# A change to a kernel

A Trainium2 kernel in raw Bass. Each change is traced through the code before it is run; then its result is given, and at the end why.

## The inputs

From the reference program:

~~~python
kernel_name = 'mk_seq_preln_d2_jaxref_r4_ba83b3'
~~~

The reference program's inputs, by name, type and shape:

~~~text
L0_attn_x: float32 [8, 512, 256]
L0_attn_Wq: float32 [256, 256]
L0_attn_Aq: float32 [256, 8]
L0_attn_Bq: float32 [8, 256]
L0_attn_Wk: float32 [256, 256]
L0_attn_Ak: float32 [256, 8]
L0_attn_Bk: float32 [8, 256]
L0_attn_Wv: float32 [256, 256]
L0_attn_Av: float32 [256, 8]
L0_attn_Bv: float32 [8, 256]
L0_attn_Wp: float32 [256, 256]
L0_ffn_gate_w: float32 [8, 256]
L0_ffn_gate_bank: float32 [8, 256, 512]
L0_ffn_up_bank: float32 [8, 256, 512]
L0_ffn_down_bank: float32 [8, 512, 256]
L1_attn_W_in: float32 [3072, 256]
L1_attn_b_in: float32 [3072]
L1_attn_W_out: float32 [256, 1024]
L1_attn_b_out: float32 [256]
L1_ffn_w_gate: float32 [704, 256]
L1_ffn_w_up: float32 [704, 256]
L1_ffn_w_down: float32 [256, 704]
~~~

## The kernel

This version passes the check below. Parts that the changes do not touch are left out, as marked.

~~~python
from contextlib import ExitStack
import math
import numpy as np
import concourse.bass as bass
from concourse import mybir
from concourse.alu_op_type import AluOpType as ALU
ACT = mybir.ActivationFunctionType
AX = mybir.AxisListType
F32, F16, BF16 = mybir.dt.float32, mybir.dt.float16, mybir.dt.bfloat16
I32, U32 = mybir.dt.int32, mybir.dt.uint32
P = 128
B, T, D = 8, 512, 256
N_TOK = B * T
N_TILES = N_TOK // P
QT = T // P
C = D // P
HEADS = 16
GROUP_TILES = ((0, 1), (2,), (3,))
GROUP_COLS = [sum((i + 1) * P for i in g) for g in GROUP_TILES]
GROUPS = len(GROUP_TILES) * HEADS
EPS = 1e-5
NEG = -1.0e30
DH0 = D // HEADS
TERMS0 = 6 * DH0
K0 = TERMS0 + 6
DH1 = 64
W1_SCALE = 64.0
V_SCALE = 16.0
E, H0 = 8, 512
W_SCALE = 16.0
SLOTS = N_TOK // P + E - 1
RAW_RING = 2
L1_PARTS = (SLOTS - 7) // 2
GU_LEN, DN_LEN = 2 * D // P * H0, H0 // P * D
# ... lines 35 to 41 stand in the diff
DVE_ORDER = ("OMNWL", "OLWMN")
LAG_PH, LAG_PL = 3, 4
class Tally:
    def __init__(self, per):
        self.per, self.n, self.trip = per, 0, None
    def add(self, k=1):
        self.n += k
    def enter(self, trip):
        self.trip, self.mark = trip, self.n
    def leave(self, trips):
        assert self.n - self.mark == self.per, (self.n - self.mark, self.per)
        self.n, self.trip = self.mark + self.per * trips, None
    def value(self, back=0):
        v = self.n - back
        return v if self.trip is None else self.trip * self.per + v
def wait(eng, sem, value):
    if isinstance(value, int) and value <= 0:
        return
    eng.wait_ge(sem, value)
def layernorm_stats(block, stats, s_bn, n_bn, s_st, s_sd):
    mv, sd = stats["mv"], stats["sd"]
    @block.vector
    def _(dve):
        for t in range(N_TILES):
            if n_bn:
                wait(dve, s_bn, n_bn - N_TILES + t + 1)
            dve.bn_aggr(mv[:, t, :], stats["bn"][:, t, :]).then_inc(s_st, 1)
        dve.wait_ge(s_st, N_TILES)
        dve.tensor_scalar(sd[:, :], mv[:, :, 1], EPS, None, ALU.add).then_inc(s_st, 1)
        dve.wait_ge(s_sd, 1)
        dve.reciprocal(stats["rstd"][:, :], sd[:, :]).then_inc(s_sd, 1)
    @block.scalar
    def _(act):
        act.wait_ge(s_st, N_TILES + 1)
        act.activation(sd[:, :], sd[:, :], ACT.Sqrt).then_inc(s_sd, 1)
def attention(block, layer, x_sb, stats, consts, w, sem, sb, banks, aside=None):
    LAG_T, LAG_HI, LAG_LO, LAG_PV, LAG_WA, LAG_WV = LAGS[layer]
    LAG_OUT = LAG_PV + 3
    L1 = layer == 1
    if L1:
        AT_1 = (1, 2, 4, 6, 8, 12, 14, 15, 16, 18, 19, 21)
        AT_XT = (19, 20, 22, 23)
        AT_0 = (24, 26, 28, 30, 33, 34, 36, 38, 39, 40, 42, 43)
        AT_PROJ, YT_LAG = (55, 56, 57, 58), 1
    else:
        AT_1, AT_XT, AT_0 = (4, 8, 11, 14), (20, 22, 25, 26), (29, 32, 35, 38)
        AT_PROJ, YT_LAG = (57, 58, 60, 61), 3
    DH = DH1 if L1 else DH0
    HC = P // DH
    CHUNKS = HEADS // HC
    FILLS = 2 if L1 else 1
    QW = 128 if L1 else K0
    KW = 192 if L1 else K0
    VW = 130 if L1 else 51
    OW = 65 if L1 else 51
    PIECES = 12 if L1 else 4
    S, PT, W, ob = banks[0:2], banks[2:5], banks[5:7], banks[7]
    LOW = F16 if L1 else BF16
    ident_f, ident_b, ident_h, mask = consts["ident_f"], consts["ident_b"], consts["ident_h"], consts["mask"]
    ident_l = ident_h if L1 else ident_b
    q_stage = sb(f"q_stage{layer}", [P, 2, QT, 8, QW], LOW)
    k_stage = sb(f"k_stage{layer}", [P, 2, QT, 8, KW], LOW)
    v_stage = sb(f"v_stage{layer}", [P, 2, QT, 8, VW], LOW)
    stack = sb(f"stack{layer}", [P, 2, (1 + FILLS) * T], LOW)
    xn = sb(f"xn{layer}", [P, 2, D], F32)
    xnT = sb(f"xnT{layer}", [P, 2, C, T] if L1 else [P, C, T], F16 if L1 else F32)
    prob = [sb(f"prob{layer}_{g}", [P, n], F32) for g, n in enumerate(GROUP_COLS)]
    p_hi = [sb(f"p_hi{layer}_{g}", [P, 2, n], F16) for g, n in enumerate(GROUP_COLS)]
    p_lo = [sb(f"p_lo{layer}_{g}", [P, 2, n], F16) for g, n in enumerate(GROUP_COLS)]
    one = sb(f"one{layer}", [P, 1], F32)
    neg_max = sb(f"neg_max{layer}", [P, QT], F32)
    y = sb(f"y{layer}", [P, 2, QT, P], F32)
    yT = sb(f"yT{layer}", [P, CHUNKS, T], F32)
    rsum = sb(f"rsum{layer}", [P, 2 if L1 else 1, QT * (1 if L1 else HC)], F32)
    if L1:
        t_buf = sb("t_buf", [P, 4, 512], F32)
        xn_part = sb("xn_part", [P, 2, 2, D], F16)
        rope_u = sb("rope_u", [P, 2, 8, 64], F32)
        rope_w = sb("rope_w", [P, 8, 64], F32)
        rope_z = sb("rope_z", [P, 2, 8, 64], F32)
# ... lines 122 to 152 left out
    def work(k, last):
        out = []
        nxt = [] if last else [1]
        h, r = divmod(k, 3)
# ... lines 157 to 203 left out
    def _(pe):
# ... lines 205 to 232 left out
        def pv(b, h, g):
# ... lines 234 to 240 left out
            for i in GROUP_TILES[g]:
                o = ob[:, i * OW:(i + 1) * OW]
                for kt in range(i + 1):
                    hi, lo = p_hi[g][:, h % 2, off:off + P], p_lo[g][:, h % 2, off:off + P]
                    off += P
                    v = v_stage[:, h // 8, kt, h % 8, :]
                    a, z = kt == 0, kt == i
# ... lines 248 to 334 left out
        def slot(cur, off, k, last):
            b = cur + off
            for part in PE_ORDER[layer]:
# ... lines 338 to 341 left out
                elif part == "P" and 0 <= k - LAG_PV < GROUPS:
                    pv(b, (k - LAG_PV) // 3, (k - LAG_PV) % 3)
# ... lines 344 to 437 left out
    def _(dve):
# ... lines 439 to 540 left out
        def slot(cur, off, k, last):
            b = cur + off
            h, r = divmod(k - LAG_OUT, 3)
# ... lines 544 to 655 left out
def attention0(block, x_sb, stats, consts, w, sem, sb, banks, lags, at):
    LAG_T, LAG_EV, LAG_PV = lags
    LAG_WA, LAG_WV = 0, 1
    AT_1, AT_XT, AT_0, AT_OT, AT_YT, AT_PROJ = at
    DH, HC = DH0, 8
    CHUNKS, QUADS = HEADS // HC, HEADS // 4
    PIECES = 4
    VW = 32
    KT_COLS = [(QT - kt) * P for kt in range(QT)]
# ... lines 665 to 706 left out
    s_proj = sem("x_updated")
    s_const = sem("stages_prepared")
    s_one = sem("one_ready")
    def work(k, last):
        out = []
        nxt = [] if last else [1]
        h, r = divmod(k, 3)
        if 0 <= k < GROUPS and r == 0:
            out += [("stack", 0, h + 1)] if h + 1 < HEADS else [("stack", 1, 0) for _ in nxt]
        out += [("piece", 0, 1, p) for p, at_ in enumerate(AT_1) if at_ == k]
        for _ in nxt:
            out += [("xT", 1, j) for j, at_ in enumerate(AT_XT) if at_ == k]
            out += [("piece", 1, 0, p) for p, at_ in enumerate(AT_0) if at_ == k]
        out += [("oT", 0, c) for c in range(QUADS) if k == 12 * c + AT_OT]
        out += [("yT", 0, c) for c in range(CHUNKS) if k == 24 * c + 12 + AT_YT]
        out += [("proj", 0, i) for i, at_ in enumerate(AT_PROJ) if at_ == k]
        return out
    assert AT_PROJ[-1] - GROUPS < 12 + AT_YT
    TAIL = AT_PROJ[-1] + 1 + LAG_WV
    FILLS_W = HEADS + 2 * PIECES + QT + QUADS + CHUNKS + QT
    assert FILLS_W % 2 == 0
    class Banks:
        def __init__(self):
            self.bank = 0
            self.t = Tally(FILLS_W - HEADS)
        def next(self, kind):
            self.bank = 1 - self.bank
            if kind != "stack":
                self.t.add()
            return self.bank, self.t.value()
    def run(eng, prologue, slot, tallies, next_batch=lambda: None):
        def batch(b, first, last):
            next_batch()
            for k in range(GROUPS):
                slot(b, 0, k, last)
                if not first and k + GROUPS < TAIL:
                    slot(b, -1, k + GROUPS, False)
        prologue()
        batch(0, True, False)
        with eng.Fori(1, B - 1) as b:
            for t in tallies:
                t.enter(b - 1)
            batch(b, False, False)
        for t in tallies:
            t.leave(B - 2)
        batch(B - 1, False, True)
        for k in range(GROUPS, TAIL):
            slot(B - 1, 0, k, True)
    @block.tensor
    def _(pe):
        work_banks = Banks()
        def scores(b, h, g):
            G = b * GROUPS + 3 * h + g
            if g == 0:
                wait(pe, s_stev[h % 2], b * (HEADS // 2) + h // 2 + 1)
            wait(pe, s_exp, G - 1)
            off = 0
            for i in GROUP_TILES[g]:
                L = (i + 1) * P
                out = S[(3 * h + g) % 2][:, off:off + L]
                pe.matmul(out, stack[0:K0, h % 2, i * P:(i + 1) * P], stack[0:K0, h % 2, T:T + L], start=True, stop=False)
                last = pe.matmul(out[:, L - P:L], ident_b[:, :], mask[:, :], start=False, stop=True)
                off += L
            last.then_inc(s_scores, 1)
        def transpose_probs(b, h, r):
            H = b * HEADS + h
            if r == 0:
                wait(pe, s_exp, 3 * (H + 1))
                wait(pe, s_pta, H)
            else:
                wait(pe, s_ptv, 2 * H - 2 + r)
            for n, (i, kt) in enumerate(T_GROUPS[r]):
                g, off = IN_GROUP[i]
                last = pe.transpose(PT[r][:, n * P:(n + 1) * P],
                                    prob[g][:, h % 2, off + kt * P:off + (kt + 1) * P], ident_f[:, :])
            last.then_inc(s_pt, 1)
        def pv(b, c, part):
            Q = b * QUADS + c
            if part == 0:
                wait(pe, s_oT, Q)
# ... lines 787 to 798 stand in the diff
            b = cur + off
            bank, _ = work_banks.next(kind)
            if taken[bank]:
                s, per, ago, c = taken[bank]
                wait(pe, s, (cur + ago) * per + c)
            out = W[bank][:, :]
            if kind == "stack":
                h, = a
                if h % 8 == 0:
                    wait(pe, s_piece, (2 * b + h // 8 + 1) * PIECES)
                for stage, col in ((q_stage, 0), (k_stage, T)):
                    for j in range(QT):
                        last = pe.transpose(out.bitcast(BF16)[0:K0, col + j * P:col + (j + 1) * P],
                                            stage[:, h // 8, j, h % 8, :], ident_b[:, :])
                last.then_inc(s_st, 1)
                taken[bank] = (s_stev[h % 2], HEADS // 2, off, h // 2 + 1)
                return
            if kind == "xT":
                j, = a
                wait(pe, s_xn, b * QT + j + 1)
                for c in range(C):
                    last = pe.transpose(out[:, c * P:(c + 1) * P], xn[:, j % 2, c * P:(c + 1) * P], ident_f[:, :])
                taken[bank] = (s_xnT, QT, off, j + 1)
            elif kind == "piece":
                half, j = a
                wait(pe, s_xnT, b * QT + j + 1)
                for c in range(C):
                    last = pe.matmul(out[:, 0:384], xnT[:, c, j * P:(j + 1) * P], w["in"][:, c, half * 384:half * 384 + 384],
                                     start=c == 0, stop=c == C - 1)
                taken[bank] = (s_taken, 2 * PIECES, off, half * PIECES + j + 1)
            elif kind == "oT":
                c, = a
                wait(pe, s_oT, b * QUADS + c + 1)
                for i in range(QT):
                    last = pe.transpose(out[:, i * P:(i + 1) * P], oT[:, i * P:(i + 1) * P], ident_f[:, :])
                taken[bank] = (s_y, QUADS, off, c + 1)
            elif kind == "yT":
                c, = a
                wait(pe, s_y, b * QUADS + 2 * c + 2)
                for i in range(QT):
                    last = pe.transpose(out[:, i * P:(i + 1) * P], y[:, c % 2, i, :], ident_f[:, :])
                taken[bank] = (s_yT, CHUNKS, off, c + 1)
            else:
                i, = a
                wait(pe, s_yT, (b + 1) * CHUNKS)
                for c in range(CHUNKS):
                    last = pe.matmul(out[:, 0:D], yT[:, c, i * P:(i + 1) * P], w["out"][:, c, :],
                                     start=c == 0, stop=c == CHUNKS - 1)
                taken[bank] = (s_proj, QT, off, i + 1)
            last.then_inc(s_fill, 1)
        def next_batch():
            for bank in range(2):
                if taken[bank]:
                    s, per, ago, c = taken[bank]
                    taken[bank] = (s, per, ago - 1, c)
        def prologue():
            pe.wait_ge(s_const, 1)
            for j in range(QT):
                fill(0, 0, "xT", j)
            for p in range(PIECES):
                fill(0, 0, "piece", 0, p)
            fill(0, 0, "stack", 0)
        def slot(cur, off, k, last):
            b = cur + off
            if k < GROUPS:
                scores(b, k // 3, k % 3)
            if 0 <= k - LAG_T < GROUPS:
                transpose_probs(b, (k - LAG_T) // 3, (k - LAG_T) % 3)
# ... lines 867 to 873 stand in the diff
    def _(act):
        work_banks = Banks()
        def exp(b, h, g):
            wait(act, s_max, b * GROUPS + 3 * h + g + 1)
            if g == 0:
                wait(act, s_pt, 3 * (b * HEADS + h - 1))
            off = 0
            for i in GROUP_TILES[g]:
                L = (i + 1) * P
                last = act.activation(prob[g][:, h % 2, off:off + L], S[(3 * h + g) % 2][:, off:off + L], ACT.Exp, bias=neg_max[:, i:i + 1])
                off += L
            last.then_inc(s_exp, 1)
        def take_probs(b, h):
            H = b * HEADS + h
            wait(act, s_pt, 3 * H + 1)
            wait(act, s_pv, b * QUADS + h // 4 - 1)
            act.activation(probT[:, (h // 4) % 2, h % 4, T_AT[0]:T_AT[1]], PT[0][:, :], ACT.Copy).then_inc(s_pta, 1)
        def take_out(b, c):
            Q = b * QUADS + c
            wait(act, s_pv, Q + 1)
            wait(act, s_y, Q)
            act.activation(oT[:, :], ob[:, :], ACT.Copy).then_inc(s_oT, 1)
        def take(kind, b, *a):
            bank, n = work_banks.next(kind)
            if kind == "stack":
                h, = a
                if h % 2 == 0:
                    wait(act, s_st, b * HEADS + h + 1)
                    wait(act, s_scores, 3 * (b * HEADS + h - 1))
                    act.activation(stack[0:K0, 0, :], W[bank][:, :].bitcast(BF16)[0:K0, :], ACT.Copy).then_inc(s_stev[0], 1)
            elif kind == "xT":
                j, = a
                wait(act, s_fill, n)
                act.activation(xnT[:, :, j * P:(j + 1) * P],
                               W[bank][:, 0:D].rearrange("p (c n) -> p c n", c=C), ACT.Copy).then_inc(s_xnT, 1)
            elif kind == "piece":
                half, p = a
                m = b * 8 + half * 4 + p
                wait(act, s_fill, n)
                wait(act, s_piece, m - 1)
                act.activation(parts[:, p % 2, :, 0, :],
                               W[bank][:, 0:256].rearrange("p (h d) -> p h d", d=DH), ACT.Copy).then_inc(s_ph, 1)
            elif kind == "yT":
                c, = a
                wait(act, s_fill, n)
                act.activation(yT[:, c, :], W[bank][:, :], ACT.Copy).then_inc(s_yT, 1)
        def prologue():
            for j in range(QT):
                take("xT", 0, j)
            for p in range(PIECES):
                take("piece", 0, 0, p)
            take("stack", 0, 0)
        def slot(cur, off, k, last):
            b = cur + off
            h, r = divmod(k - LAG_T - LAG_EV, 3)
            if r == 0 and 0 <= h < HEADS:
# ... lines 930 to 936 stand in the diff
                take(kind, b + ahead, *a)
        run(act, prologue, slot, [work_banks.t])
    @block.vector
    def _(dve):
        work_banks = Banks()
        def row_max(b, h, g):
            G = b * GROUPS + 3 * h + g
            wait(dve, s_scores, G + 1)
            off = 0
            for i in GROUP_TILES[g]:
                L = (i + 1) * P
                last = dve.tensor_reduce(neg_max[:, i:i + 1], S[(3 * h + g) % 2][:, off:off + L], AX.X, ALU.max, negate=True)
                off += L
            last.then_inc(s_max, 1)
        def take_probs(b, h, r):
            H = b * HEADS + h
            wait(dve, s_pt, 3 * H + r + 1)
            wait(dve, s_pv, b * QUADS + h // 4 - 1)
            dve.tensor_copy(probT[:, (h // 4) % 2, h % 4, T_AT[r]:T_AT[r + 1]],
                            PT[r][:, 0:T_AT[r + 1] - T_AT[r]]).then_inc(s_ptv, 1)
        def take(kind, b, *a):
            bank, n = work_banks.next(kind)
            if kind == "stack":
                h, = a
                if h % 2:
                    wait(dve, s_st, b * HEADS + h + 1)
                    wait(dve, s_scores, 3 * (b * HEADS + h - 1))
                    dve.tensor_copy(stack[0:K0, 1, :], W[bank][:, :].bitcast(BF16)[0:K0, :]).then_inc(s_stev[1], 1)
            elif kind == "piece":
                half, p = a
                m = b * 2 * PIECES + half * PIECES + p
                wait(dve, s_fill, n)
                wait(dve, s_piece, m - 1)
                dve.wait_ge(s_ph, m + 1)
                dve.tensor_tensor(rest[:, p % 2, :, :], W[bank][:, 0:256].rearrange("p (h d) -> p h d", d=DH),
                                  parts[:, p % 2, :, 0, :], ALU.subtract)
                wait(dve, s_pv, (b - 1) * QUADS + 2 * half + 2)
                dve.tensor_copy(v_stage[:, half, p, :, 0:DH],
                                W[bank][:, 256:384].rearrange("p (h d) -> p h d", d=DH)).then_inc(s_taken, 1)
            elif kind == "oT":
                c, = a
                Q = b * QUADS + c
                o = W[bank][:, :].rearrange("p (i j d) -> p i j d", j=4, d=VW)
                wait(dve, s_fill, n)
                dve.reciprocal(rsum[:, :].rearrange("p (i j) -> p i j", j=4), o[:, :, :, DH]).then_inc(s_rs, 1)
                wait(dve, s_rs, Q + 1)
                wait(dve, s_yT, b * CHUNKS + c // 2 - 1)
                half = (c % 2) * 4 * DH
                dve.tensor_tensor(y[:, (c // 2) % 2, :, half:half + 4 * DH].rearrange("p i (j d) -> p i j d", d=DH),
                                  o[:, :, :, 0:DH],
                                  rsum[:, :].rearrange("p (i j) -> p i j", j=4).unsqueeze(3).to_broadcast([P, QT, 4, DH]),
                                  ALU.mult).then_inc(s_y, 1)
            elif kind == "proj":
                i, = a
                tile = b * QT + i
                wait(dve, s_fill, n)
                dve.tensor_tensor(x_sb[:, bass.ds(tile, 1), :].rearrange("p o d -> p (o d)"),
                                  x_sb[:, bass.ds(tile, 1), :].rearrange("p o d -> p (o d)"),
                                  W[bank][:, 0:D], ALU.add).then_inc(s_proj, 1)
                wait(dve, s_proj, tile + 1)
                dve.bn_stats(stats["bn"][:, bass.ds(tile, 1), :].rearrange("p o d -> p (o d)"),
                             x_sb[:, bass.ds(tile, 1), :].rearrange("p o d -> p (o d)"))
        def normalize(b, j):
            tile = b * QT + j
            wait(dve, s_xnT, tile - 1)
            dve.tensor_scalar(xn[:, j % 2, :], x_sb[:, bass.ds(tile, 1), :].rearrange("p o d -> p (o d)"),
                              stats["mv"][:, bass.ds(tile, 1), 0], stats["rstd"][:, bass.ds(tile, 1)],
                              ALU.subtract, ALU.mult).then_inc(s_xn, 1)
        def prologue():
            for j in range(QT):
                normalize(0, j)
                take("xT", 0, j)
            for p in range(PIECES):
                take("piece", 0, 0, p)
            take("stack", 0, 0)
        def slot(cur, off, k, last):
            b = cur + off
            if k < GROUPS:
                row_max(b, k // 3, k % 3)
            if k + 1 in AT_XT and not last:
# ... lines 1017 to 1019 left out
            h, r = divmod(k - LAG_T - LAG_EV, 3)
# ... lines 1021 to 1214 left out
def moe_route(nc, d, x_sb, stats, ident_f, sem, sb, s_ln, xs, raw, w_gu, w_dn, pos, tile_expert, banks):
# ... lines 1216 to 1258 left out
    after = range(ALONG, E * W_PIECES)
    with nc.Block() as block:
# ... lines 1261 to 1271 left out
        def _(dve):
            def weights_low(k):
                (raw_, lo), (_, hi) = cut(*divmod(k, W_PIECES), 1), cut(*divmod(k, W_PIECES), 0)
# ... lines 1275 to 1370 left out
        def _(act):
            def weights_high(k):
                e, q = divmod(k, W_PIECES)
# ... lines 1374 to 1397 left out
def moe_experts(nc, d, l1, ident_h, sem, sb, xs, ys, w_gu, w_dn, tile_expert, banks):
    HC = H0 // P
# ... lines 1400 to 1886 left out
def build(nc, d, out):
    with ExitStack() as ctx:
# ... lines 1889 to 1912 left out
        with ExitStack() as scope:
# ... lines 1914 to 1970 left out
            with nc.Block() as block:
                attention0(block, x_sb, stats, consts, {"in": w_in, "out": w_out, "alibi_q": al_q, "alibi_k": al_k},
                           lambda n: sem(n + "_a0"), psb, banks, LAGS0, AT0)
# ... lines 1974 to 2039 left out
~~~

## The check

Each version is built for the chip and then run in the instruction-level simulator with its race detector on. The run must end, and the outputs must be finite and agree with the reference within bounds. A version can fail by a data race, a semaphore race, a deadlock, NaN or inf, wrong values, a read of memory that it has not written, or a refusal by the build. The simulator fills memory that was never written with NaN and refuses most reads of bytes that still belong to an earlier tile. The race detector takes semaphore waits and drains, with what follows from them, as order. Queue order serves between TensorE's matmuls and transposes, except in the row-tile case below; on another engine it does not order a compute instruction's write after an earlier compute instruction's read, whatever the distance. It also counts as data races, when nothing orders them, two engines on one PSUM bank and 32-partition quadrant, reads included; two matmuls from different row tiles of one tiling mode into one bank and quadrant; and two Pool instructions in which different Q7 cores both read or both write the same 16 partitions, the cores being counted from each operand's start partition. A wait on an engine's compute instruction covers its earlier compute instructions. Most reads of SBUF or PSUM bytes last written under another tensor's name are refused, padding included.

## Change 1, to the kernel above

~~~diff
--- before.py
+++ after.py
@@ -35,7 +35,7 @@
 H1 = 704
 FP4_BLOCK = 16
 LAGS0 = (4, 1, 8)
-AT0 = ((8, 11, 13, 15), (20, 22, 25, 26), (31, 34, 36, 39), 20, 22, (61, 62, 64, 65))
+AT0 = ((9, 12, 14, 16), (20, 22, 25, 26), (32, 35, 37, 40), 22, 24, (63, 64, 66, 67))
 LAGS = ((2, 2, 3, 4, 0, 1), (2, 2, 3, 4, 0, 1))
 PE_ORDER = ("STFP", "STPF")
 ACT_ORDER = ("HEW", "PHWE")
@@ -787,12 +787,12 @@
                 wait(pe, s_taken, b * 2 * PIECES + (c // 2 + 1) * PIECES)
                 wait(pe, s_pta, 4 * (Q + 1))
                 wait(pe, s_ptv, 8 * (Q + 1))
-            for kt in ((0, 3), (1, 2))[part]:
+            for kt in (part,):
                 for j in range(4):
                     last = pe.matmul(ob[32 * j:32 * j + VW, kt * P:T], v_stage[:, c // 2, kt, 4 * (c % 2) + j, :],
                                      probT[:, c % 2, j, KT_AT[kt]:KT_AT[kt] + KT_COLS[kt]],
-                                     start=kt == 0, stop=kt == 2, tile_position=(0, 32 * j))
-            if part == 1:
+                                     start=kt == 0, stop=kt == QT - 1, tile_position=(0, 32 * j))
+            if part == QT - 1:
                 last.then_inc(s_pv, 1)
         taken = [None, None]
         def fill(cur, off, kind, *a):
@@ -867,7 +867,7 @@
             for kind, ahead, *a in work(k, last):
                 fill(cur, off + ahead, kind, *a)
             c, part = divmod(k - 9 - LAG_PV, 12)
-            if 0 <= c < QUADS and part < 2:
+            if 0 <= c < QUADS and part < QT:
                 pv(b, c, part)
         run(pe, prologue, slot, [work_banks.t], next_batch)
     @block.scalar
@@ -930,7 +930,7 @@
                 take_probs(b, h)
             if k < GROUPS:
                 exp(b, k // 3, k % 3)
-            c, r = divmod(k - 11 - LAG_PV, 12)
+            c, r = divmod(k - 13 - LAG_PV, 12)
             if r == 0 and 0 <= c < QUADS:
                 take_out(b, c)
             for kind, ahead, *a in work(k - LAG_WA, last):
~~~

### Trace

1. Hunks.
- Hunk 1, `AT0`: AT_1 (9,12,14,16), AT_0 (32,35,37,40), AT_OT 20→22, AT_YT 22→24, AT_PROJ (63,64,66,67). AT_XT is unchanged. It moves fills of W banks, `TAIL` and the assert.
- Hunk 2, `pv`: one kt per part, `stop` at kt 3, `s_pv` raised at part 3. It touches `ob`, `v_stage`, `probT`.
- Hunk 3: PE calls `pv` for parts 0..3, slots 17+12c .. 20+12c.
- Hunk 4: ACT `take_out` moves from slot 19+12c to 21+12c (`s_pv`, `s_y`, `oT`, `s_oT`).

2. Build. The assert gives 67−48=19 < 12+24=36. TAIL=69, so tail slots 48..68 run beside slots 0..20 of the next batch, after the current slot. The number of fills per batch is unchanged: oT at 22,34,46,58, yT at 36,60, proj up to 67. `FILLS_W` parity holds.

3. Accumulation. kt 0 has `start` and writes columns 0:512 in four quadrants; kt 1,2,3 add into 128:512, 256:512, 384:512. Only the order of summation differs. All four are column tiles at row position 0.

4. Can `pv` groups interleave in `ob`? Quad 3 runs at 53..56, i.e. next-batch slots 5..8; the next quad 0 starts at 17. Part 0 has `wait(pe, s_oT, Q)`, met by take_out(Q−1) at 21+12(c−1)=9+12c, eight slots earlier. For c=0 that is tail slot 57, or 9. `ob` is read before it is restarted.

5. take_out(c) at ACT slot 21+12c needs `s_pv` Q+1, raised at PE slot 20+12c, and `s_y` Q from the oT of quad c−1, filled at 10+12c and taken by DVE at 11+12c. The PE oT fill at 22+12c needs `s_oT`, raised one slot before. The gaps of the old version (18, 19, 20) are kept at 20, 21, 22.

6. `probT` reuse: `wait(act, s_pv, b * QUADS + h // 4 - 1)`. take_probs(h) stands at 3h+5. For h=8 (slot 29) it needs quad 0 done at 20; for h=12 (41) quad 1 at 32; next batch h=0 (slot 5, or 53) needs quad 2 at 44; h=4 (17, or 65) needs quad 3 at 56. Each producer lies earlier.

7. `v_stage` overwrite: `wait(dve, s_pv, (b - 1) * QUADS + 2 * half + 2)`.
- Half 0 of batch b+1, DVE slot 33: needs 4b+2, quad 1 of b, raised at PE slot 32 after the fill. Does PE slot 32 depend on DVE slot 33? Its fill takes a bank held by an earlier fill, taken at DVE slot ≤32, and `pv` part 3 has no wait. No cycle; the margin equals the old 30/31/32 shifted to 32/32/33.
- Half 1 of batch b, PE fill at 9, DVE slot 10: needs 4b, quad 3 of b−1, raised at tail 56, or slot 8. Closed.
- `s_pv` is attached to the last matmul; the Trainium skill, "TensorE: Matmul & The Clock Gate", states that matmuls finish in program order, so the single increment covers the group.

8. Readers of pieces. The stack for h=8 fills at slot 21 and waits `s_piece` (2b+2)·4; the last AT_1 piece fills at 16. The next batch's stack 0 fills at 45; the last AT_0 piece fills at 40, DVE at 41. The engine that raises `s_piece` is left out. It has four slots, one fewer than before. Stage overwrite: half 0 stacks end at slot 18, half 1 at 42, both before the moved pieces, which only come later.

9. W bank alternation in the merged order: stacks at multiples of 3; pieces 9,12,14,16; tail oT at 10, yT at 12, proj at 15,16,18,19. Three fills in one slot would hit a bank not yet taken.
- Slot 12: stack, piece, then tail yT. The yT fill gets the stack's bank and waits `s_stev[h%2]` for h=5, odd, taken by DVE with LAG_WV=1 at slot 13.
- DVE slot 13 opens with `row_max`, which waits `s_scores` G+1 of slot 13, and PE issues scores(13) after the yT fill. If the take follows `row_max`, this is a cycle.

10. Tested against the old values: tail oT at 56→8, yT at 58→10, proj 13,14,16,17; pieces 8,11,13,15; stacks at 9,12,15. Old slots hold at most two fills (8, 13, 15), so the triple is new. The second half: new 36 has stack and yT, 22 has xT and oT, two each.

11. The cycle in batch 1, slot 12. `work(12)` yields ("stack",0,5), then piece 1; tail k=60 yields yT c=1 (24+12+24). Banks X, Y, X. PE waits `s_stev[1]` ≥ 8+3=11. DVE raises it in `take("stack", h=5)`, for `work(k - LAG_WV)` at k=13; that call is left out, but `row_max` is the first action of the printed slot, and TAIL adding LAG_WV supports the lag. `row_max` needs `s_scores` 48+14=62; PE has raised 61. DVE tail slot 60 before it takes work(59), which is empty.

12. Weighing. Steps 2–8 close. Step 11 gives PE waiting on DVE and DVE waiting on PE on every schedule, from batch 1 slot 12. The forecast is a deadlock.

Verdict before the run: it deadlocks (chance of passing: 4 in 100).

### Result

The version deadlocked.

~~~text
DeadlockException: Deadlock detected!
simulate(): machine quiescent with 8 timeline(s) still parked — deadlock:
  Core 0: DVE waits for PE, PE waits for DVE.
  The program has branches, so an instruction said to be still to come may never run.
  Core 0: DVE is stuck at I-4292 (TensorReduce, kernel.py:948): scores_ready_a0 (Sem124) is 61 and must be >= 62. PE I-963 (Matmult, kernel.py:768) adds 1 on each pass of its loop, and PE is stuck in that loop at I-1245; 95 more instructions would add to it.
  Core 0: PE is stuck at I-1245 (EventSemaphore, just before kernel.py:839): stack_odd_ready_a0 (Sem134) is 10 and must be >= 11. DVE I-4152 (TensorCopy, kernel.py:964) adds 1 on each pass of its loop, and DVE is stuck in that loop at I-4292; 15 more instructions would add to it.
  Core 0: PL is stuck at I-5399 (TensorTensor, kernel.py:1034): piece_taken_a0 (Sem136) is 13 and must be >= 14. DVE I-4260 (TensorCopy, kernel.py:974) adds 1 on each pass of its loop, and DVE is stuck in that loop at I-4292; 11 more instructions would add to it.
  Core 0: SP is stuck at I-5605 (EventSemaphore, just before kernel.py:1266): barrier_Pool_Activation_PE_DVE_SP_release (Sem97) is 0 and must be >= 1. PL I-5608 (EventSemaphore) would add 4, but comes 124 instructions after I-5399, where PL is stuck; 6 more instructions would add to it.
  Core 0: ACT is stuck at I-3211 (Activation, kernel.py:919): w
~~~

## Trying a fix

Steps 9 to 11 found it. DVE I-4292 lacks `scores_ready_a0` 62 (has 61); PE I-1245 lacks `stack_odd_ready_a0` 11 (has 10). The 24 in `AT0` makes slot 12's third fill. The yT fill needs its own slot; PL and SP merely follow, and ACT's line is cut.

~~~diff
--- before.py
+++ after.py
@@ -36,5 +36,5 @@
 FP4_BLOCK = 16
 LAGS0 = (4, 1, 8)
-AT0 = ((9, 12, 14, 16), (20, 22, 25, 26), (32, 35, 37, 40), 22, 24, (63, 64, 66, 67))
+AT0 = ((9, 12, 14, 16), (20, 22, 25, 26), (32, 35, 37, 40), 22, 25, (63, 64, 66, 67))
 LAGS = ((2, 2, 3, 4, 0, 1), (2, 2, 3, 4, 0, 1))
 PE_ORDER = ("STFP", "STPF")
~~~

The yT fills move to 37 and 61, which is merged slot 13. Slot 12 keeps two fills, slot 37 gains a second, and no slot has three, so each fill's bank was last used in an earlier slot. The projections from 63 still follow yT, the fill count and parity stay, and the assert reads 19 < 37. The remaining risk is a left-out Pool or DVE wait that the first deadlock hid. Chance of passing: 88 in 100.

The patched version passed the check.

The run confirms that yT at 37 and 61 ends the deadlock; the patched version was not run on a chip. The patch cures the fault, adds no wait and keeps hunks 2 and 3 whole. It gives up one slot between yT and the first projection, now two. "The yT fill needs its own slot" is false: slot 37 also holds a piece, and two fills per slot are safe. No other printed place needs mending.

## Why change 1 failed

The code decides the case: `Banks.next` alternates two W banks, so `fill` waits for the release of the fill two places earlier, and a third fill in one slot waits for the first. In the original `attention0` no merged slot held more than two. A chip would hang too (not run): both waits are in the program, and the Trainium skill, "PSUM — Partial Sum Buffer", states that VectorE's queue is strict FIFO.

The trace in hindsight. The forecast was right, and steps 9 and 11 decided it.

Step 7 is false in "the margin equals the old 30/31/32 shifted to 32/32/33": `s_pv` to the DVE take was two slots (30 to 32) and is now one (32 to 33). No cycle follows from it. Step 7 also names the wrong engine in "taken at DVE slot ≤32": the fill at 32 reuses the bank of stack h=10, filled at 27, which ACT releases through `s_stev[0]`; its conclusion stands.

Step 11 rested on the left-out DVE call of `work`; the message settles it, with DVE stuck in TensorReduce before the stack copy. Step 8 rested on the left-out producer of `s_piece`; the patched version keeps all the moved pieces, 9, 12, 14, 16 and 32, 35, 37, 40, so four slots suffice in the simulator.

To carry over. When slot constants move in a schedule whose tail overlaps the next batch, list the merged fills per slot against the number of rotating banks. If a fill reuses a bank filled in the same slot, check whether its consumer releases it only after a wait on the producer's next slot.
